# A change to a kernel

A Trainium2 kernel in raw Bass. Each change is traced through the code before it is run; then its result is given, and at the end why.

## The inputs

From the reference program:

~~~python
kernel_name = 'mk_adaln_attn_ffn_d2_seqx_r4_0f3c48'
~~~

The reference program's inputs, by name, type and shape:

~~~text
x: float32 [4, 512, 512]
fside_BxSxS_0: float32 [4, 512, 512]
cond_512: float32 [4, 128]
L0_cond_w: float32 [512]
L0_cond_u: float32 [512]
L0_attn_Wq: float32 [512, 512]
L0_attn_Wk: float32 [512, 512]
L0_attn_Wv: float32 [512, 512]
L0_attn_Wo: float32 [512, 512]
L0_attn_bo: float32 [512]
L0_cond2_w: float32 [512]
L0_cond2_u: float32 [512]
L0_ffn_rg_w: float32 [16, 512]
L0_ffn_ru_w: float32 [16, 512]
L0_ffn_extra_scale: float32 [16]
L0_ffn_extra_bias: float32 [16]
L0_ffn_Wg: float32 [16, 352, 512]
L0_ffn_Wu: float32 [16, 352, 512]
L0_ffn_Wd: float32 [16, 512, 352]
L0_ffn_Sg: float32 [704, 512]
L0_ffn_Su: float32 [704, 512]
L0_ffn_Sd: float32 [512, 704]
L1_cond_w: float32 [512]
L1_cond_u: float32 [512]
L1_attn_conv_w: float32 [512, 1, 4]
L1_attn_conv_b: float32 [512]
L1_attn_xproj_w: float32 [160, 512]
L1_attn_dtproj_w: float32 [512, 128]
L1_attn_dtproj_b: float32 [512]
L1_attn_A_log: float32 [512, 16]
L1_attn_D_skip: float32 [512]
L1_cond2_w: float32 [512]
L1_cond2_u: float32 [512]
L1_ffn_conv_w: float32 [512, 2]
L1_ffn_Wq: float32 [512, 256]
L1_ffn_Wk: float32 [512, 256]
L1_ffn_Wv: float32 [512, 512]
L1_ffn_Wg: float32 [512, 512]
L1_ffn_router_w: float32 [16, 32, 2]
L1_ffn_Wout: float32 [512, 512]
~~~

## The kernel

This version passes the check below. Parts that the changes do not touch are left out, as marked.

~~~python
from contextlib import ExitStack
import concourse.bass as bass
from concourse import mybir
F32 = mybir.dt.float32
I32 = mybir.dt.int32
U32 = mybir.dt.uint32
BF16 = mybir.dt.bfloat16
ALU = mybir.AluOpType
ACT = mybir.ActivationFunctionType
AX = mybir.AxisListType
ZERO = 1
P = 128
NB = 4
T = 512
C = 512
NC = C // P
NT = T // P
NK = NB * NC
NLAYER = 4
HEADS = 16
# ... lines 21 to 25 left out
EPS = 1e-5
E = 16
TOPK = 4
I = 352
# ... lines 30 to 33 left out
WBUF = 3
# ... lines 35 to 41 left out
        self.eng, self.sem, self.base, self.n = eng, sem, 0, 0
# ... lines 43 to 46 left out
    def sync(self):
        self.eng.wait_ge(self.sem, ZERO + self.base + self.n)
# ... lines 49 to 55 left out
def build(nc, io):
    ctx = ExitStack()
    with ctx:
        fresh = []
        def sem(name, stack=None):
            fresh.append((stack or ctx).enter_context(nc.semaphore(name)))
            return fresh[-1]
# ... lines 63 to 67 left out
                def _(sp):
                    for s in fresh:
                        sp.sem_inc(s, ZERO)
            fresh.clear()
        def sb(name, shape, dt=F32, stack=None):
            return (stack or ctx).enter_context(nc.sbuf_tensor(name, shape, dt))
# ... lines 74 to 78 left out
                def _(sp):
                    for s in held:
                        sp.sem_clear(s)
            stack.close()
        X = sb("X", [P, NK * T])
# ... lines 84 to 92 left out
        G_dram = nc.dram_tensor("G_scratch", [NLAYER * NK, P, T], F32, kind="Internal").ap()
# ... lines 94 to 125 left out
        def wkv_vector(dve, m, s, lk, own, euv_here=False, direct=False):
# ... lines 127 to 217 left out
                def _(pool):
                    pool.memset(ones[:], 1.0).then_inc(c_pool, 1)
                    pool.memset(ident[:], 0.0).then_inc(c_pool, 1)
                    pool.wait_ge(c_pool, ZERO + 2)
                    pool.affine_select(out=ident[:], in_=ident[:], compare_op=ALU.not_equal, fill=1.0, base=0,
                                       pattern=[[-1, P]], channel_multiplier=1).then_inc(c_pool, 1)
                    with pool.Fori(0, FIRST // 2) as i:
                        for s in range(2):
                            wkv_gpsimd(pool, i, s)
                @block.tensor
                def _(pe):
                    pe.wait_ge(c_pool, ZERO + 1)
                    pe.wait_ge(c_in, ZERO + 48)
                    pe.matmul(psum[0][:, 0:NB], ones[:], condT[:], start=True, stop=True).then_inc(c_pe, 1)
                @block.scalar
                def _(act):
                    act.wait_ge(c_pe, ZERO + 1)
                    act.activation(tf[:], psum[0][:, 0:NB], ACT.Sigmoid).then_inc(c_act, 1)
                    act.activation(ew[:], wst[:], ACT.Exp).then_inc(c_act, 1)
                    act.wait_ge(c_act, ZERO + 2)
                    act.activation(dcy[:], ew[:], ACT.Exp, scale=-1.0).then_inc(c_act, 1)
                    with act.Fori(0, FIRST // 2) as i:
                        for s in range(2):
                            wkv_scalar(act, i, s)
# ... lines 242 to 277 left out
        attention(nc, io, {**locals(), "sem": stage_sem, "pair": lambda n: [stage_sem(n + "0"), stage_sem(n + "1")]})
# ... lines 279 to 282 left out
def attention(nc, io, g):
    sb, sem, pair, X, ident, psum, G_dram = (g[k] for k in ("sb", "sem", "pair", "X", "ident", "psum", "G_dram"))
    wk_own, banks = g["wk_own"], g["banks"]
    ps_s, ps_t, ps_p, ps_c = psum[0:4], psum[4:6], psum[6], psum[7]
# ... lines 287 to 290 left out
    BUNCH = [[(0, 1, 2, 3)], [(0, 1), (2, 3)], [(0,), (1,), (2,), (3,)], [(0,), (1,), (2,), (3,)]]
# ... lines 292 to 303 left out
    def projected(x):
        b, s = x // ROW, x % ROW
        kind, row, part = [("q", b, 1), ("k", b, 1), ("o", b - 1, 0), ("o", b - 1, 1), ("o", b - 1, 2), ("o", b - 1, 3),
# ... lines 307 to 320 left out
    with ExitStack() as st:
        g["wkv_buffers"](st, "a")
        zeros = sb("zeros", [P, C], stack=st)
        wq, wk, wv, wo = (sb(f"at_w{n}", [P, NC, C], stack=st) for n in "qkvo")
# ... lines 325 to 337 left out
        rb = sb("rb", [P, T], stack=st)
# ... lines 339 to 363 left out
        with nc.Block() as block:
# ... lines 365 to 399 left out
            def _(pool):
                pool.memset(mask[:], 0.0).then_inc(a_mask, 1)
                pool.memset(zeros[:], 0.0).then_inc(a_mask, 1)
                pool.wait_ge(a_mask, ZERO + 2)
                pool.affine_select(out=mask[:], in_=mask[:], compare_op=ALU.is_ge, fill=MASKED, base=0,
                                   pattern=[[-1, P]], channel_multiplier=1).then_inc(a_mask, 1)
                for j in range(TILES):
                    g["wkv_gpsimd"](pool, *tile_at(j)[:2])
            @block.tensor
            def _(pe):
                def product(kind, b, part, out):
                    rc = r[b % 2]
# ... lines 412 to 417 left out
                def project(x):
                    kind, b, part = projected(x)
                    n = use_no[kind, b, part]
                    if n:
                        pe.wait_ge(a_pf, ZERO + n)
                    else:
                        pe.wait_ge(a_hf, ZERO + 1)
                    if kind == "o":
                        if b == 0 and part == 0:
                            pe.wait_ge(a_w[3], ZERO + 16)
                        pe.wait_ge(a_cn, ZERO + b * NHG + NHG)
                    else:
                        pe.wait_ge(a_r, ZERO + b + 1)
                    product(kind, b, part, ps_p[:]).then_inc(a_pr, 1)
# ... lines 432 to 472 left out
                def context(x):
                    grp, qt = x // NT, x % NT
                    b, hg = grp // NHG, grp % NHG
                    last = len(BUNCH[qt]) - 1
# ... lines 477 to 520 left out
            def _(act):
# ... lines 522 to 524 left out
                def evict(x):
                    kind, b, part = projected(x)
                    if kind == "o":
                        return
                    act.wait_ge(a_pr, ZERO + use_no[kind, b, part] + 1)
                    grp = b * NHG + part
                    if kind == "q":
                        act.activation(qT[grp % 2][:], ps_p[:], ACT.Copy, scale=float(DH) ** -0.5).then_inc(a_pf, 1)
                    elif kind == "k":
                        act.activation(kT[grp % 2][:], ps_p[:], ACT.Copy).then_inc(a_pf, 1)
                    else:
                        act.wait_ge(a_pv, ZERO + (b - 1) * ROW)
                        act.activation(v[b % 2][:, part, :], ps_p[:], ACT.Copy).then_inc(a_pf, 1)
# ... lines 538 to 549 left out
                def sigmoid(b):
                    if b >= 2:
                        act.wait_ge(a_pr, ZERO + use_no["k", b - 2, NHG - 1] + 1)
                    act.activation(r[b % 2][:].rearrange("p c t -> p (c t)"), X[:, b * NC * T:(b + 1) * NC * T],
                                   ACT.Sigmoid).then_inc(a_sig, 1)
# ... lines 555 to 565 left out
                def turned(x):
                    for i, heads in enumerate(BUNCH[x % NT]):
                        q, w = turn_no[x, i], slot_no[x, i]
                        if w >= RING:
                            act.wait_ge(a_pv, ZERO + slot_step[w - RING] + 1)
                        act.wait_ge(a_t, ZERO + q + 1)
                        n = len(heads) * (x % NT + 1) * P
                        act.activation(probT[w % RING][:, 0:n], ps_t[q % 2][:, 0:n], ACT.Copy).then_inc(a_te, 1)
# ... lines 574 to 599 left out
            def _(dve):
                own = Steps(dve, wk_own)
                own.n = FIRST * g["WKV_OWN"]
                def gated(b):
                    dve.wait_ge(a_g, ZERO + b * 16 + 16)
                    dve.wait_ge(a_sig, ZERO + b + 1)
                    rc = r[b % 2][:].rearrange("p c t -> p (c t)")
# ... lines 607 to 642 left out
                def add(b, m, bank):
                    xk = X[:, (b * NC + m) * T:(b * NC + m + 1) * T]
                    return dve.scalar_tensor_tensor(xk, bank, bo[:, m:m + 1], xk, ALU.add, ALU.add)
# ... lines 646 to 681 left out
def experts(nc, io, g):
    sb, sem, pair, X, ident, psum, G_dram = (g[k] for k in ("sb", "sem", "pair", "X", "ident", "psum", "G_dram"))
# ... lines 684 to 686 left out
    with ExitStack() as keep:
# ... lines 688 to 713 left out
        with ExitStack() as st:
# ... lines 715 to 726 left out
            before = sb("before", [P, P], stack=st)
# ... lines 728 to 743 left out
            with nc.Block() as block:
                @block.sync
                def _(sp):
# ... lines 747 to 758 left out
                    sp.dma_start(ebias[:], io["ebias"].to_broadcast([P, E])).then_inc(m_in, 16)
                    sp.dma_start(escale[:], io["escale"].to_broadcast([P, E])).then_inc(m_in, 16)
# ... lines 761 to 850 left out
                def _(act):
                    for b in range(NB):
                        if b >= 2:
                            act.wait_ge(m_r, ZERO + b - 1)
                        act.activation(sig[b % 2][:], X[:, b * NC * T:(b + 1) * NC * T], ACT.Sigmoid).then_inc(m_sig, 1)
                    def shared(b, copies):
                        for j, (_, n) in enumerate(SJ):
                            p, m = j % 2, b * (NSJ // 2) + j // 2
                            act.wait_ge(s_gu[p], ZERO + m + 1)
                            act.activation(ssl[p][0:n, :], ps_g[p][0:n, :], ACT.Silu).then_inc(s_sl[p], 1)
                            if copies:
                                act.activation(suu[p][0:n, :], ps_u[p][0:n, :], ACT.Copy).then_inc(s_sl[p], 1)
                    shared(0, True)
                    for t in range(TT):
                        p = t % 2
                        act.wait_ge(m_t[p], ZERO + t // 2 + 1)
                        act.activation(rtok[:, t, :], ps_t[p][:], ACT.Copy).then_inc(m_te[p], 1)
# ... lines 868 to 876 left out
                def _(dve):
# ... lines 878 to 903 left out
                    dve.tensor_tensor(S["s"], S["t0"], over_e(rt1["m"]), ALU.subtract).then_inc(m_d, 1)
# ... lines 905 to 970 left out
        GW, DW = NC * I, len(IJ) * C
        with ExitStack() as st:
            g["wkv_buffers"](st, "b")
            wg = sb("wg", [P, WBUF * GW], stack=st)
# ... lines 975 to 986 left out
            with nc.Block() as block:
                @block.sync
                def _(sp):
                    def load(n, m, q):
                        sp.wait_ge(b_tx[q % 2], ZERO + m)
                        sp.dma_start(xg[q][:], Xe[bass.ds(n * P, P)]).then_inc(b_x[q], 16)
# ... lines 993 to 1020 left out
                    for p in range(2):
                        sp.wait_ge(b_st[p], ZERO + 16 * NBLK // 2)
                        sp.wait_ge(g["wk_store"][p], ZERO + 16 * 2 * NK)
                @block.gpsimd
                def _(pool):
                    def load(e, s, first=False):
# ... lines 1027 to 1048 left out
                def _(pe):
# ... lines 1050 to 1056 left out
                    def gate(n, m, p, par):
# ... lines 1058 to 1107 left out
                def _(act):
# ... lines 1109 to 1112 left out
                    def evict_y(n, m, p):
                        act.wait_ge(b_y, ZERO + n + 1)
                        act.wait_ge(b_st[p], ZERO + m * 16)
                        act.activation(ys[p][:], ps_y[:], ACT.Copy).then_inc(b_ye, 1)
                    def body(i, tiles, first=False, last=False):
                        for q in range(UN):
                            n, m, p = i * UN + q, i * 2 + q // 2, q % 2
                            act.wait_ge(b_gate[p], ZERO + m + 1)
                            act.activation(sl[p][:], ps_g[p][:, 0:I], ACT.Silu).then_inc(b_sl[p], 1)
# ... lines 1122 to 1171 left out
def state_space(nc, io, g):
    sb, sem, pair, X, ident, psum, G_dram = (g[k] for k in ("sb", "sem", "pair", "X", "ident", "psum", "G_dram"))
    C_dram = nc.dram_tensor("C_scratch", [NS, T], F32, kind="Internal").ap()
    RING = 4
    TAPS = 4
# ... lines 1177 to 1198 left out
    SCALED = 2
    quarter = [slice(q * 32, q * 32 + 32) for q in range(P // 32)]
    v_in, v_c, v_sig, v_r, v_wf, v_cst, v_du, v_dl, v_a, v_dg = (
        sem(n) for n in ("v_in", "v_c", "v_sig", "v_r", "v_wf", "v_cst", "v_du", "v_dl", "v_a", "v_dg"))
# ... lines 1203 to 1212 left out
    with ExitStack() as st:
# ... lines 1214 to 1229 left out
        taps = sb("v_taps", [P, NC, TAPS], stack=st)
# ... lines 1231 to 1241 left out
        with nc.Block() as block:
            @block.sync
            def _(sp):
                sp.dma_start(taps[:], io["taps"]).then_inc(v_in, 16)
                sp.dma_start(cvec[:], io["cvec"]).then_inc(v_in, 16)
                sp.dma_start(xw[:], io["xprojT"].rearrange("(c p) n -> p c n", p=P)).then_inc(v_in, 16)
                sp.dma_start(dw[:], io["dtprojT"]).then_inc(v_in, 16)
                sp.dma_start(alog[:], io["alog"]).then_inc(v_in, 16)
# ... lines 1250 to 1267 left out
            def _(pool):
# ... lines 1269 to 1281 left out
                halves = [slice(0, NC // 2), slice(NC // 2, NC)]
                def delta_of(b):
                    pool.wait_ge(v_wf, ZERO + use_no["dl", b, NC - 1] + 1)
                    pool.wait_ge(v_ln, ZERO + b + 1)
                    for part in halves:
                        ins = pool.tensor_tensor(delta[b % 2][:, part, :], relu[:, part, :], delta[b % 2][:, part, :], ALU.add)
                    ins.then_inc(v_dl, 1)
                def product(b):
                    pool.wait_ge(v_dl, ZERO + b + 1)
                    for part in halves:
                        ins = pool.tensor_tensor(du[:, part, :], delta[b % 2][:, part, :], u[b][:, part, :], ALU.mult)
                    ins.then_inc(v_du, 1)
# ... lines 1294 to 1298 left out
                for m in range(ALL):
# ... lines 1300 to 1303 left out
                    for half in range(2):
                        two = slice(half * 2, half * 2 + 2)
                        pool.wait_ge(v_h, ZERO + m * NC + half * 2 + 2)
# ... lines 1307 to 1316 left out
            def _(pe):
# ... lines 1318 to 1332 left out
                def convolve(b, c):
                    pe.wait_ge(v_r, ZERO + b + 1)
                    for j in range(TAPS):
                        for r in range(NC):
                            mm = pe.matmul(ps_w[quarter[r], :], diag[quarter[c], r, j, :],
                                           R[quarter[c], b * NC + r, j:j + T], start=j == 0, stop=j == TAPS - 1)
                    return mm
                def project_dt(b):
                    pe.wait_ge(v_wf, ZERO + use_no["cv", b, NC - 1] + 1)
# ... lines 1342 to 1439 left out
            def _(act):
                def sigmoid(b):
                    act.wait_ge(d_x, ZERO + (b + 1) * NT)
                    if b:
                        act.wait_ge(v_r, ZERO + b)
                    act.activation(sig[:].rearrange("p c t -> p (c t)"), X[:, b * NC * T:(b + 1) * NC * T], ACT.Sigmoid
                                   ).then_inc(v_sig, 1)
# ... lines 1447 to 1450 left out
                def softplus(b, c):
# ... lines 1452 to 1455 left out
                    act.activation(d, ps_w[:], ACT.Abs, bias=cvec[:, 1, c:c + 1]).then_inc(v_soft, 1)
                    act.activation(relu[:, c, :], ps_w[:], ACT.Relu, bias=cvec[:, 1, c:c + 1]).then_inc(v_wf, 1)
                    act.wait_ge(v_soft, ZERO + i * 2 + 1)
                    act.activation(d, d, ACT.Exp, scale=-1.0).then_inc(v_soft, 1)
                def logarithm(b):
                    act.wait_ge(v_soft, ZERO + (b + 1) * NC * 2)
                    act.activation(delta[b % 2][:], delta[b % 2][:], ACT.Ln, bias=1.0).then_inc(v_ln, 1)
# ... lines 1463 to 1488 left out
                def row(b):
                    act.wait_ge(v_wf, ZERO + use_no["du", b, NT - 1] + 1)
                    for n in range(NS):
# ... lines 1492 to 1494 left out
                        for tt in range(SCALED):
                            act.activation(scaled[m % 2][:, tt, :], duT[b % 2][:, tt, :], ACT.Copy,
                                           scale=bT[b % 2][:, tt, n:n + 1])
                        for tt in range(SCALED, NT):
                            ins = act.activation(bd[m % 2][:, tt - SCALED, :], ident[:], ACT.Copy,
                                                 scale=bT[b % 2][:, tt, n:n + 1])
                        ins.then_inc(v_bd, 1)
# ... lines 1502 to 1512 left out
                        if m == 2:
                            sigmoid(NB - 1)
                            act.wait_ge(v_sig, ZERO + NB)
                            act.activation(sig[:], sig[:], ACT.Copy, scale=g["tfs"][:, NB - 1:NB]).then_inc(v_sig, 1)
# ... lines 1517 to 1519 left out
                act.activation(A[:], aexp[:], ACT.Copy, scale=-1.0).then_inc(v_a, 1)
                act.wait_ge(v_a, ZERO + 2)
                sigmoid(0)
                for t in range(TT):
                    for use in FRONT.get(t, []):
                        take(*use)
                    if t == 7:
                        sigmoid(1)
                    elif t == 11:
                        sigmoid(2)
                for b in range(NB):
                    row(b)
            @block.vector
            def _(dve):
                def row_of(b, c):
                    return X[:, (b * NC + c) * T:(b * NC + c + 1) * T]
                def add(t):
                    p, b = t % NT, t // NT
                    at = X[:].rearrange("p (k t) -> p k t", k=NK)[:, b * NC:b * NC + NC, p * P:p * P + P]
                    dve.wait_ge(d_done[p], ZERO + b + 1)
                    dve.tensor_tensor(at, at, ps_y[p][:].rearrange("p (c t) -> p c t", c=NC), ALU.add).then_inc(d_x, 1)
# ... lines 1541 to 1591 left out
                for c in range(NC):
                    for j in range(TAPS):
                        dve.tensor_scalar(diag[:, c, j, :], eye[:], taps[:, c, j:j + 1], None, ALU.mult
# ... lines 1595 to 1597 left out
                for t in range(TT):
# ... lines 1599 to 1605 left out
                    elif t == 9:
                        gated(1)
                    elif t == 12:
                        delta_of(0)
                        product(0)
                    elif t == 13:
                        gated(2)
                for b in range(NB):
                    row(b)
                take(NB - 1)
def linear_attention(nc, io, g):
    sb, sem, pair, X, ident, psum, G_dram = (g[k] for k in ("sb", "sem", "pair", "X", "ident", "psum", "G_dram"))
# ... lines 1618 to 1627 stand in the diff
    with ExitStack() as st:
# ... lines 1629 to 1641 stand in the diff
        oT = sb("f_oT", [P, NC, L * P], stack=st)
# ... lines 1643 to 1698 stand in the diff
                            mm = pe.transpose(ps_t[l % 2][:, c * P:c * P + P], o[:, l, c * P:c * P + P], ident[:])
                        mm.then_inc(f_t[l % 2], 1)
                    for p in range(2):
                        pe.wait_ge(f_te[p], ZERO + t * 2 + 2)
                    for m in range(NC):
                        if t or m >= 2:
                            pe.wait_ge(f_out, ZERO + t * NC + m - 1)
                        for c in range(NC):
# ... lines 1707 to 1718 stand in the diff
                    if t:
                        act.wait_ge(f_cv, ZERO + t * 2 * NC)
                    act.activation(r[:], X[:].rearrange("p (k t) -> p k t", k=NK)[:, :, t * P:t * P + P], ACT.Sigmoid
# ... lines 1722 to 1763 stand in the diff
                    for l in range(L):
# ... lines 1765 to 1779 stand in the diff
                    own.sync()
                def convolve(t):
                    dve.wait_ge(f_g, ZERO + t * 16 + 16)
                    dve.wait_ge(f_sig, ZERO + t + 1)
# ... lines 1784 to 1792 stand in the diff
                    dve.wait_ge(f_cv, ZERO + t * 2 * NC + NC)
                    for c in range(NC):
                        dve.scalar_tensor_tensor(cv[:, NC + c::NC, :], r[:, c:NK - NC:NC, :], taps[:, c, 0:1],
                                                 cv[:, NC + c::NC, :], ALU.mult, ALU.add).then_inc(f_cv, 1)
                def add(t, m):
                    dve.wait_ge(f_w[m % 2], ZERO + t * 2 + m // 2 + 1)
                    if m == 0 and t:
                        dve.wait_ge(f_st, ZERO + t * 16)
# ... lines 1801 to 1881 stand in the diff
    hk = C // 2 // HEADS
    inv = (1.0 / 10000.0 ** (np.arange(0, hk, 2, dtype=np.float32) / hk)).astype(np.float32)
    a = np.arange(NB, dtype=np.float32)[:, None] * inv[None, :]
    return np.stack([np.cos(a), np.sin(a)]).astype(np.float32).reshape(1, -1)
def prepare(inputs):
    import numpy as np
    n = {k: np.asarray(v) for k, v in inputs.items()}
    def tiles(a):
        return np.ascontiguousarray(a.reshape(NB, T, NC, P).transpose(0, 2, 3, 1).reshape(NK, P, T))
    def columns(a):
        return np.ascontiguousarray(a.reshape(-1, P).T)
    inner = np.arange(C).reshape(NC, NC, 32).transpose(1, 0, 2).reshape(C)
    names = ["L0_cond", "L0_cond2", "L1_cond", "L1_cond2"]
    return {
# ... lines 1896 to 1907 left out
        "taps": np.ascontiguousarray(n["L1_attn_conv_w"].reshape(NC, P, 4).transpose(1, 0, 2)),
        "cvec": columns(np.stack([n["L1_attn_conv_b"], n["L1_attn_dtproj_b"], n["L1_attn_D_skip"]])[:, inner]).reshape(P, 3, NC),
        "alog": np.ascontiguousarray(n["L1_attn_A_log"][inner].reshape(NC, P, NS).transpose(1, 0, 2)),
        "Wqk": np.ascontiguousarray(np.concatenate([n["L1_ffn_Wq"], n["L1_ffn_Wk"]], 1)),
        "fWv": n["L1_ffn_Wv"], "fWg": n["L1_ffn_Wg"], "fWout": n["L1_ffn_Wout"],
        "ftaps": np.ascontiguousarray(n["L1_ffn_conv_w"].reshape(NC, P, 2).transpose(1, 0, 2)),
        "fr": np.ascontiguousarray(n["L1_ffn_router_w"].reshape(C, 2).T).reshape(1, 2 * C),
        "cs": rotary(),
# ... lines 1916 to 1919 left out
def kernel(**inputs):
# ... lines 1921 to 1925 left out
    io = {k: nc.dram_tensor("in_" + k, a.shape, mybir.dt.from_np(a.dtype), kind="ExternalInput").ap()
          for k, a in arrays.items()}
    io["out"] = nc.dram_tensor("out", (NK, P, T), F32, kind="ExternalOutput").ap()
    build(nc, io)
    got = run(nc, [{"in_" + k: a for k, a in arrays.items()}], core_ids=[0]).results[0]["out"]
    return np.ascontiguousarray(got.reshape(NB, NC, P, T).transpose(0, 3, 1, 2).reshape(NB, T, C))
~~~

## The check

Each version is built for the chip and then run in the instruction-level simulator with its race detector on. The run must end, and the outputs must be finite and agree with the reference within bounds. A version can fail by a data race, a semaphore race, a deadlock, NaN or inf, wrong values, a read of memory that it has not written, or a refusal by the build. The simulator fills memory that was never written with NaN and refuses most reads of bytes that still belong to an earlier tile.

## Change 1, to the kernel above

~~~diff
--- before.py
+++ after.py
@@ -1618,10 +1618,13 @@
     L = NB
     DK = C // 2
     HK, HV = DK // HEADS, C // HEADS
+    JT = T // P
+    USES = ["d"] + ["v"] * L + ["k"] * L + ["g"] * L
+    ROUTER, VALUES, KEYS, GATES, END = 0, 1, 1 + L, 1 + 2 * L, 1 + 3 * L
     f_in, f_g, f_sig, f_r, f_cv, f_xs, f_own, f_o, f_std, f_sc, f_d, f_st, f_var, f_out = (
         sem(n) for n in ("f_in", "f_g", "f_sig", "f_r", "f_cv", "f_xs", "f_own", "f_o", "f_std", "f_sc", "f_d",
                          "f_st", "f_var", "f_out"))
-    f_p, f_pf = ([sem(f"{n}{j}") for j in range(4)] for n in ("f_p", "f_pf"))
+    f_p, f_pf, f_w2 = (sem(n) for n in ("f_p", "f_pf", "f_w2"))
     f_wt = [sem(f"f_wt{j}") for j in range(4)]
     f_t, f_te, f_w = (pair(n) for n in ("f_t", "f_te", "f_w"))
     g["start"]()
@@ -1629,13 +1632,10 @@
         wqk, wv, wg, wo = (sb(f"f_w{n}", [P, NC, C], stack=st) for n in ("qk", "v", "g", "o"))
         gt = sb("f_gt", [P, NK, P], stack=st)
         r = sb("f_rt", [P, NK, P], stack=st)
-        cv = sb("f_conv", [P, NK, P], stack=st)
-        xs = sb("f_xst", [P, NK, P], stack=st)
-        qk = [sb(f"f_qk{j}", [P, L, 2 * DK], stack=st) for j in range(2)]
-        v = [sb(f"f_v{j}", [P, L, C], stack=st) for j in range(2)]
+        xs = [sb(f"f_xst{j}", [P, NK, P], stack=st) for j in range(2)]
+        qk = [sb(f"f_qk{j}", [P, L, 2 * DK], stack=st) for j in range(3)]
+        v = [sb(f"f_v{j}", [P, L, C], stack=st) for j in range(3)]
         gate = [sb(f"f_gate{j}", [P, L, C], stack=st) for j in range(2)]
-        ra = sb("f_ra", [P, L, 2 * HEADS, HK // 2], stack=st)
-        rb = sb("f_rb", [P, L, 2 * HEADS, HK // 2], stack=st)
         rot = sb("f_rot", [P, L, 2 * HEADS, HK], stack=st)
         vw = sb("f_vw", [P, L, C], stack=st)
         o = sb("f_ot", [P, L, C], stack=st)
@@ -1643,56 +1643,79 @@
         xo = sb("f_xo", [P, NK, P], stack=st)
         cs = sb("f_cs", [P, 2, L, HK // 2], stack=st)
         taps = sb("f_taps", [P, NC, 2], stack=st)
-        rr = sb("f_rr", [P, 2, C], stack=st)
-        rd = sb("f_rd", [P, C], stack=st)
+        w2 = sb("f_w2t", [P, NC, HEADS], stack=st)
         eps = sb("f_eps", [P, 1], stack=st)
+        dd = [sb(f"f_dd{j}", [P, L * HEADS], stack=st) for j in range(3)]
         tiny = {n: sb(f"f_{n}", [P, L * HEADS], stack=st) for n in
-                ("dd", "ad", "sel", "sc_", "cnt", "rc", "fl", "mu", "var_", "std_", "rs")}
-        same = sb("f_same", [P, L, L, HEADS], stack=st)
+                ("ad", "sel", "sc_", "cnt", "rc", "fl", "mu", "var_", "std_", "rs")}
+        earlier = sb("f_earlier", [P, L, L, HEADS], stack=st)
         dots = sb("f_dots", [P, L, L, HEADS], stack=st)
         ps_p, ps_t, ps_w = psum[0:4], psum[4:6], psum[6:8]
-        JT = T // P
+        rr = o[:, 0:2, :]
+        rd = oT[:, 0, :]
+        halves = vw[:].rearrange("p l c -> p (l c)")
+        ra, rb = (halves[:, j * L * DK:(j + 1) * L * DK].rearrange("p (l h d) -> p l h d", l=L, d=HK // 2) for j in range(2))
+        same = vw[:, L - 1, DK:].rearrange("p (l m h) -> p l m h", l=L, m=L)
         with nc.Block() as block:
             @block.sync
             def _(sp):
-                sp.dma_start(taps[:], io["ftaps"]).then_inc(f_in, 16)
-                sp.dma_start(cs[:].rearrange("p a l d -> p (a l d)"), io["cs"].to_broadcast([P, 2 * L * HK // 2])
-                             ).then_inc(f_in, 16)
-                sp.dma_start(rr[:].rearrange("p a c -> p (a c)"), io["fr"].to_broadcast([P, 2 * C])).then_inc(f_in, 16)
                 def load(t):
                     if t:
                         sp.wait_ge(f_r, ZERO + t * L)
                     sp.dma_start(gt[:], G_dram[3 * NK:4 * NK].rearrange("k p t -> p k t")[:, :, t * P:t * P + P]
                                  ).then_inc(f_g, 16)
                 load(0)
-                for i, (w, n) in enumerate(((wqk, "Wqk"), (wv, "fWv"), (wg, "fWg"), (wo, "fWout"))):
+                sp.dma_start(taps[:], io["ftaps"]).then_inc(f_in, 16)
+                sp.dma_start(cs[:].rearrange("p a l d -> p (a l d)"), io["cs"].to_broadcast([P, 2 * L * HK // 2])
+                             ).then_inc(f_in, 16)
+                sp.dma_start(rr.rearrange("p a c -> p (a c)"), io["fr"].to_broadcast([P, 2 * C])).then_inc(f_in, 16)
+                for i, (w, n) in enumerate(((wv, "fWv"), (wqk, "Wqk"), (wg, "fWg"), (wo, "fWout"))):
                     sp.dma_start(w[:], io[n].rearrange("(c p) n -> p c n", p=P)).then_inc(f_wt[i], 16)
-                load(1)
+                for t in range(1, JT):
+                    load(t)
                 for t in range(JT):
-                    if t + 2 < JT:
-                        load(t + 2)
                     sp.wait_ge(f_out, ZERO + t * NC + NC)
                     sp.dma_start(io["out"].rearrange("k p t -> p k t")[:, :, t * P:t * P + P], xo[:]
                                  ).then_inc(f_st, 16)
                 sp.wait_ge(f_st, ZERO + 16 * JT)
+            @block.gpsimd
+            def _(pool):
+                pool.memset(dots[:], 0.0).then_inc(f_w2, 1)
+                pool.memset(earlier[:], 1.0).then_inc(f_w2, 1)
+                for l in range(L - 1):
+                    if l == 0:
+                        pool.wait_ge(f_w2, ZERO + 2)
+                    pool.memset(earlier[:, l, l + 1:, :], 0.0).then_inc(f_w2, 1)
             @block.tensor
             def _(pe):
-                def project(t):
-                    pe.wait_ge(f_xs, ZERO + t + 1)
+                def project(t, first, stop):
+                    if first == 0:
+                        pe.wait_ge(f_xs, ZERO + t + 1)
+                    x = xs[t % 2]
+                    for use in range(first, stop):
+                        i = t * END + use
+                        if t == 0 and use in (ROUTER, VALUES, KEYS, GATES):
+                            if use == ROUTER:
+                                pe.wait_ge(f_w2, ZERO + L + 2)
+                            else:
+                                pe.wait_ge(f_wt[use // L], ZERO + 16)
+                        if i >= 4:
+                            pe.wait_ge(f_pf, ZERO + i - 3)
+                        ps = ps_p[i % 4]
+                        if USES[use] == "d":
+                            for l in range(L):
+                                for c in range(NC):
+                                    mm = pe.matmul(ps[:, l * HEADS:(l + 1) * HEADS], x[:, l * NC + c, :], w2[:, c, :],
+                                                   start=c == 0, stop=c == NC - 1)
+                        else:
+                            w, l = {"v": wv, "k": wqk, "g": wg}[USES[use]], (use - 1) % L
+                            for c in range(NC):
+                                mm = pe.matmul(ps[:], x[:, l * NC + c, :], w[:, c, :], start=c == 0, stop=c == NC - 1)
+                        mm.then_inc(f_p, 1)
+                def output(t):
                     for l in range(L):
-                        for j, w in enumerate((wqk, wv, wg)):
-                            use = l * 3 + j
-                            if not (t or l):
-                                pe.wait_ge(f_wt[j], ZERO + 16)
-                            if t or use >= 4:
-                                pe.wait_ge(f_pf[use % 4], ZERO + t * 3 + use // 4)
-                            for c in range(NC):
-                                mm = pe.matmul(ps_p[use % 4][:], xs[:, l * NC + c, :], w[:, c, :],
-                                               start=c == 0, stop=c == NC - 1)
-                            mm.then_inc(f_p[use % 4], 1)
-                def output(t):
-                    pe.wait_ge(f_o, ZERO + t + 1)
-                    for l in range(L):
+                        if l % 2 == 0:
+                            pe.wait_ge(f_o, ZERO + t * 2 + l // 2 + 1)
                         if t or l >= 2:
                             pe.wait_ge(f_te[l % 2], ZERO + t * 2 + l // 2)
                         for c in range(NC):
@@ -1707,12 +1730,15 @@
                             mm = pe.matmul(ps_w[m % 2][:], wo[:, c, m * P:m * P + P], oT[:, c, :],
                                            start=c == 0, stop=c == NC - 1)
                         mm.then_inc(f_w[m % 2], 1)
-                project(0)
+                project(0, ROUTER, END)
+                project(1, ROUTER, END)
                 pe.wait_ge(f_wt[3], ZERO + 16)
-                for t in range(JT):
-                    if t + 1 < JT:
-                        project(t + 1)
-                    output(t)
+                for t in range(2, JT):
+                    project(t, ROUTER, GATES)
+                    output(t - 2)
+                    project(t, GATES, END)
+                output(JT - 2)
+                output(JT - 1)
             @block.scalar
             def _(act):
                 def sigmoid(t):
@@ -1722,42 +1748,38 @@
                                    ).then_inc(f_sig, 1)
                 def silu(t):
                     act.wait_ge(f_cv, ZERO + (t + 1) * 2 * NC)
-                    act.activation(xs[:], cv[:], ACT.Silu).then_inc(f_xs, 1)
-                def evict(t, use):
-                    l, j = use // 3, use % 3
-                    act.wait_ge(f_p[use % 4], ZERO + t * 3 + use // 4 + 1)
-                    if use == 0 and t >= 2:
-                        act.wait_ge(f_o, ZERO + t - 1)
-                    ps = ps_p[use % 4]
-                    if j == 0:
-                        act.activation(qk[t % 2][:, l, 0:DK], ps[:, 0:DK], ACT.Silu)
-                        ins = act.activation(qk[t % 2][:, l, DK:], ps[:, DK:], ACT.Copy)
-                    elif j == 1:
-                        ins = act.activation(v[t % 2][:, l, :], ps[:], ACT.Copy)
-                    else:
-                        ins = act.activation(gate[t % 2][:, l, :], ps[:], ACT.Silu)
-                    ins.then_inc(f_pf[use % 4], 1)
-                sigmoid(0)
-                silu(0)
-                sigmoid(1)
-                for use in range(3 * L):
-                    evict(0, use)
-                silu(1)
-                for t in range(JT):
-                    for use in range(3 * L):
-                        if t + 1 < JT:
-                            evict(t + 1, use)
-                        if use == 3 and t + 2 < JT:
-                            sigmoid(t + 2)
-                        if use == 5:
-                            act.wait_ge(f_d, ZERO + t * 2 + 1)
-                            act.activation(tiny["sc_"][:], tiny["ad"][:], ACT.Sigmoid).then_inc(f_sc, 1)
-                        if use == 8:
-                            act.wait_ge(f_d, ZERO + t * 2 + 2)
-                            act.activation(vw[:], o[:], ACT.Square).then_inc(f_sc, 1)
-                            act.wait_ge(f_var, ZERO + t + 1)
-                            act.activation(tiny["std_"][:], tiny["var_"][:], ACT.Sqrt, bias=eps[:], scale=1.0 / HV
-                                           ).then_inc(f_std, 1)
+                    act.activation(xs[t % 2][:], xs[t % 2][:], ACT.Silu).then_inc(f_xs, 1)
+                def evict(t, first, stop):
+                    for use in range(first, stop):
+                        i = t * END + use
+                        act.wait_ge(f_p, ZERO + i + 1)
+                        if use == ROUTER and t >= 3:
+                            act.wait_ge(f_o, ZERO + (t - 2) * 2)
+                        if use == GATES and t >= 2:
+                            act.wait_ge(f_o, ZERO + (t - 1) * 2)
+                        ps, l = ps_p[i % 4], (use - 1) % L
+                        if USES[use] == "d":
+                            ins = act.activation(dd[t % 3][:], ps[:, 0:L * HEADS], ACT.Copy)
+                        elif USES[use] == "k":
+                            act.activation(qk[t % 3][:, l, 0:DK], ps[:, 0:DK], ACT.Silu)
+                            ins = act.activation(qk[t % 3][:, l, DK:], ps[:, DK:], ACT.Copy)
+                        elif USES[use] == "v":
+                            ins = act.activation(v[t % 3][:, l, :], ps[:], ACT.Copy)
+                        else:
+                            ins = act.activation(gate[t % 2][:, l, :], ps[:], ACT.Silu)
+                        ins.then_inc(f_pf, 1)
+                def score(t):
+                    act.wait_ge(f_d, ZERO + t * 3 + 1)
+                    act.activation(tiny["sc_"][:], tiny["ad"][:], ACT.Sigmoid).then_inc(f_sc, 1)
+                def squares(t):
+                    for half in range(2):
+                        act.wait_ge(f_d, ZERO + t * 3 + half + 2)
+                        two = slice(half * 2, half * 2 + 2)
+                        act.activation(vw[:, two, :], o[:, two, :], ACT.Square).then_inc(f_sc, 1)
+                    act.wait_ge(f_var, ZERO + t + 1)
+                    act.activation(tiny["std_"][:], tiny["var_"][:], ACT.Sqrt, bias=eps[:], scale=1.0 / HV
+                                   ).then_inc(f_std, 1)
+                def turned(t):
                     if t:
                         for p in range(2):
                             act.wait_ge(f_w[p], ZERO + t * 2)
@@ -1765,15 +1787,40 @@
                         act.wait_ge(f_t[l % 2], ZERO + t * 2 + l // 2 + 1)
                         act.activation(oT[:, :, l * P:l * P + P], ps_t[l % 2][:].rearrange("p (c t) -> p c t", c=NC),
                                        ACT.Copy).then_inc(f_te[l % 2], 1)
-                    if t + 2 < JT:
-                        silu(t + 2)
+                sigmoid(0)
+                silu(0)
+                sigmoid(1)
+                evict(0, ROUTER, VALUES)
+                silu(1)
+                evict(0, VALUES, GATES)
+                score(0)
+                evict(0, GATES, END)
+                sigmoid(2)
+                evict(1, ROUTER, KEYS)
+                silu(2)
+                evict(1, KEYS, KEYS + 2)
+                squares(0)
+                evict(1, KEYS + 2, END)
+                score(1)
+                evict(2, ROUTER, KEYS)
+                sigmoid(3)
+                evict(2, KEYS, GATES)
+                turned(0)
+                silu(3)
+                squares(1)
+                evict(2, GATES, END)
+                score(2)
+                evict(3, ROUTER, GATES)
+                turned(1)
+                squares(2)
+                evict(3, GATES, END)
+                score(3)
+                turned(2)
+                squares(3)
+                turned(3)
             @block.vector
             def _(dve):
                 own = Steps(dve, f_own)
-                dve.wait_ge(f_in, ZERO + 48)
-                own(dve.memset(eps[:], EPS))
-                own(dve.tensor_tensor(rd[:], rr[:, 1, :], rr[:, 0, :], ALU.subtract))
-                own.sync()
                 K = {k: x[:] for k, x in tiny.items()}
                 def do(ins):
                     own(ins)
@@ -1784,9 +1831,12 @@
                     for l in range(L):
                         x, y = r[:, l * NC:(l + 1) * NC, :], gt[:, l * NC:(l + 1) * NC, :]
                         dve.scalar_tensor_tensor(x, x, g["tfs"][:, l:l + 1], y, ALU.mult, ALU.mult).then_inc(f_r, 1)
-                    if t:
-                        dve.wait_ge(f_xs, ZERO + t)
+                    if t >= 2:
+                        dve.wait_ge(f_p, ZERO + (t - 1) * END)
+                    if t == 0:
+                        dve.wait_ge(f_in, ZERO + 48)
                     dve.wait_ge(f_r, ZERO + t * L + L)
+                    cv = xs[t % 2]
                     for c in range(NC):
                         dve.tensor_scalar(cv[:, c::NC, :], r[:, c::NC, :], taps[:, c, 1:2], None, ALU.mult
                                           ).then_inc(f_cv, 1)
@@ -1801,81 +1851,119 @@
                     dve.tensor_tensor(xo[:, m::NC, :],
                                       X[:].rearrange("p (k t) -> p k t", k=NK)[:, m::NC, t * P:t * P + P],
                                       ps_w[m % 2][:].rearrange("p (l t) -> p l t", l=L), ALU.add).then_inc(f_out, 1)
+                def router():
+                    dve.wait_ge(f_in, ZERO + 48)
+                    own(dve.memset(eps[:], EPS))
+                    do(dve.tensor_tensor(rd, rr[:, 1, :], rr[:, 0, :], ALU.subtract))
+                    dve.wait_ge(f_wt[0], ZERO + 16)
+                    do(dve.tensor_tensor(vw[:], wv[:], rd.rearrange("p (o c) -> p o c", o=1).to_broadcast([P, NC, C]),
+                                         ALU.mult))
+                    dve.wait_ge(f_w2, ZERO + L + 1)
+                    dve.tensor_reduce(w2[:].rearrange("p c h -> p (c h)"),
+                                      vw[:].rearrange("p c (h d) -> p (c h) d", d=HV), AX.X, ALU.add).then_inc(f_w2, 1)
                 def attend(t):
-                    V, QK = v[t % 2], qk[t % 2]
-                    for j in range(4):
-                        dve.wait_ge(f_pf[j], ZERO + t * 3 + 3)
-                    do(dve.tensor_tensor(vw[:], V[:], rd[:].rearrange("p (o c) -> p o c", o=1).to_broadcast([P, L, C]),
-                                         ALU.mult))
-                    do(dve.tensor_reduce(K["dd"], vw[:].rearrange("p l (h d) -> p (l h) d", d=HV), AX.X, ALU.add))
-                    own(dve.tensor_scalar(K["sel"], K["dd"], 0.0, None, ALU.is_gt))
-                    dve.scalar_tensor_tensor(K["ad"], K["dd"], -1.0, K["dd"], ALU.mult, ALU.max).then_inc(f_d, 1)
-                    if t:
-                        add(t - 1, 1)
+                    V, QK = v[t % 3], qk[t % 3]
+                    last = t == JT - 1
+                    dve.wait_ge(f_pf, ZERO + t * END + VALUES)
+                    own(dve.tensor_scalar(K["sel"], dd[t % 3][:], 0.0, None, ALU.is_gt))
+                    dve.scalar_tensor_tensor(K["ad"], dd[t % 3][:], -1.0, dd[t % 3][:], ALU.mult, ALU.max).then_inc(f_d, 1)
+                    own.sync()
+                    dve.wait_ge(f_pf, ZERO + t * END + GATES)
                     q4 = QK[:].rearrange("p l (h d) -> p l h d", d=HK)
                     x1, x2 = q4[:, :, :, 0:HK // 2], q4[:, :, :, HK // 2:]
                     cos, sin = (cs[:, a].rearrange("p l (o d) -> p l o d", o=1).to_broadcast([P, L, 2 * HEADS, HK // 2])
                                 for a in range(2))
-                    own(dve.tensor_tensor(ra[:], x1, cos, ALU.mult))
-                    do(dve.tensor_tensor(rb[:], x2, sin, ALU.mult))
-                    do(dve.tensor_tensor(rot[:, :, :, 0:HK // 2], ra[:], rb[:], ALU.subtract))
-                    if t:
-                        add(t - 1, 2)
-                    own(dve.tensor_tensor(ra[:], x2, cos, ALU.mult))
-                    do(dve.tensor_tensor(rb[:], x1, sin, ALU.mult))
-                    do(dve.tensor_tensor(rot[:, :, :, HK // 2:], ra[:], rb[:], ALU.add))
-                    if t:
-                        add(t - 1, 3)
+                    own(dve.tensor_tensor(ra, x1, cos, ALU.mult))
+                    do(dve.tensor_tensor(rb, x2, sin, ALU.mult))
+                    do(dve.tensor_tensor(rot[:, :, :, 0:HK // 2], ra, rb, ALU.subtract))
+                    own(dve.tensor_tensor(ra, x2, cos, ALU.mult))
+                    do(dve.tensor_tensor(rb, x1, sin, ALU.mult))
+                    do(dve.tensor_tensor(rot[:, :, :, HK // 2:], ra, rb, ALU.add))
                     sel = K["sel"].rearrange("p (l h) -> p l h", l=L)
+                    do(dve.tensor_tensor(same, K["sel"].rearrange("p (o l h) -> p o l h", o=1, l=L)
+                                         .to_broadcast([P, L, L, HEADS]),
+                                         K["sel"].rearrange("p (l o h) -> p l o h", l=L, o=1)
+                                         .to_broadcast([P, L, L, HEADS]), ALU.is_equal))
+                    do(dve.tensor_tensor(same, same, earlier[:], ALU.mult))
+                    do(dve.tensor_reduce(K["cnt"], same.rearrange("p l m h -> p l h m"), AX.X, ALU.add))
+                    own(dve.reciprocal(K["rc"], K["cnt"]))
+                    if t >= 2:
+                        add(t - 2, 2)
+                        add(t - 2, 3)
                     for l in range(L):
                         n = l + 1
                         ql = rot[:, l:l + 1, 0:HEADS, :].rearrange("p o h d -> p o (h d)").to_broadcast([P, n, DK])
                         km = rot[:, 0:n, HEADS:, :].rearrange("p m h d -> p m (h d)")
-                        own(dve.tensor_tensor(same[:, l, 0:n, :], sel[:, 0:n, :],
-                                              sel[:, l:l + 1, :].to_broadcast([P, n, HEADS]), ALU.is_equal))
                         do(dve.tensor_tensor(vw[:, 0:n, 0:DK], km, ql, ALU.mult))
-                        own(dve.tensor_reduce(K["cnt"].rearrange("p (l h) -> p l h", l=L)[:, l, :],
-                                              same[:, l, 0:n, :].rearrange("p m h -> p h m"), AX.X, ALU.add))
                         do(dve.tensor_reduce(dots[:, l, 0:n, :], vw[:, 0:n, 0:DK].rearrange("p m (h d) -> p m h d", d=HK),
                                              AX.X, ALU.add))
-                        own(dve.tensor_tensor(dots[:, l, 0:n, :], dots[:, l, 0:n, :], same[:, l, 0:n, :], ALU.mult))
-                    do(dve.reciprocal(K["rc"], K["cnt"]))
-                    dve.wait_ge(f_sc, ZERO + t * 2 + 1)
+                    do(dve.tensor_tensor(dots[:], dots[:], same, ALU.mult))
+                    dve.wait_ge(f_sc, ZERO + t * 3 + 1)
                     do(dve.scalar_tensor_tensor(K["fl"], K["sc_"], float(HK) ** -0.5, K["rc"], ALU.mult, ALU.mult))
-                    fl = K["fl"].rearrange("p (l h) -> p l h", l=L)
+                    do(dve.tensor_tensor(dots[:], dots[:], K["fl"].rearrange("p (l o h) -> p l o h", l=L, o=1)
+                                         .to_broadcast([P, L, L, HEADS]), ALU.mult))
+                    if t + 2 < JT:
+                        convolve(t + 2)
                     if t:
                         for p in range(2):
                             dve.wait_ge(f_t[p], ZERO + t * 2)
-                    for l in range(L):
-                        n = l + 1
-                        do(dve.tensor_tensor(dots[:, l, 0:n, :], dots[:, l, 0:n, :],
-                                             fl[:, l:l + 1, :].to_broadcast([P, n, HEADS]), ALU.mult))
-                        do(dve.tensor_tensor(vw[:, 0:n, :].rearrange("p m (h d) -> p m h d", d=HV),
-                                             V[:, 0:n, :].rearrange("p m (h d) -> p m h d", d=HV),
-                                             dots[:, l, 0:n, :].rearrange("p m (h o) -> p m h o", o=1)
-                                             .to_broadcast([P, n, HEADS, HV]), ALU.mult))
-                        do(dve.tensor_reduce(o[:, l, :], vw[:, 0:n, :].rearrange("p m c -> p c m"), AX.X, ALU.add))
-                    o3 = o[:].rearrange("p l (h d) -> p (l h) d", d=HV)
-                    def wide(a):
-                        return a.rearrange("p (n o) -> p n o", o=1).to_broadcast([P, L * HEADS, HV])
-                    do(dve.tensor_reduce(K["mu"], o3, AX.X, ALU.add))
+                    def weighed(out, l, m):
+                        n = m.stop - m.start
+                        return dve.tensor_tensor(out.rearrange("p m (h d) -> p m h d", d=HV),
+                                                 V[:, m, :].rearrange("p m (h d) -> p m h d", d=HV),
+                                                 dots[:, l, m, :].rearrange("p m (h o) -> p m h o", o=1)
+                                                 .to_broadcast([P, n, HEADS, HV]), ALU.mult)
+                    own(weighed(o[:, 0:1, :], 0, slice(0, 1)))
+                    do(weighed(vw[:, 0:2, :], 1, slice(0, 2)))
+                    do(dve.tensor_tensor(o[:, 1, :], vw[:, 0, :], vw[:, 1, :], ALU.add))
+                    do(weighed(vw[:, 0:3, :], 2, slice(0, 3)))
+                    do(dve.tensor_tensor(vw[:, 0, :], vw[:, 0, :], vw[:, 1, :], ALU.add))
+                    do(dve.tensor_tensor(o[:, 2, :], vw[:, 0, :], vw[:, 2, :], ALU.add))
+                    do(weighed(vw[:], 3, slice(0, 4)))
+                    do(dve.tensor_tensor(vw[:, 0:2, :], vw[:, 0:2, :], vw[:, 2:4, :], ALU.add))
+                    do(dve.tensor_tensor(o[:, 3, :], vw[:, 0, :], vw[:, 1, :], ALU.add))
+                    if last:
+                        add(t - 1, 0)
+                    def wide(a, half):
+                        n = L * HEADS // 2
+                        return a[:, half * n:(half + 1) * n].rearrange("p (n o) -> p n o", o=1).to_broadcast([P, n, HV])
+                    def part(a, half):
+                        return a[:, half * 2:half * 2 + 2, :].rearrange("p l (h d) -> p (l h) d", d=HV)
+                    some = [slice(half * L * HEADS // 2, (half + 1) * L * HEADS // 2) for half in range(2)]
+                    for half in range(2):
+                        own(dve.tensor_reduce(K["mu"][:, some[half]], part(o, half), AX.X, ALU.add))
+                    own.sync()
                     do(dve.tensor_scalar(K["mu"], K["mu"], 1.0 / HV, None, ALU.mult))
-                    dve.tensor_tensor(o3, o3, wide(K["mu"]), ALU.subtract).then_inc(f_d, 1)
-                    dve.wait_ge(f_sc, ZERO + t * 2 + 2)
-                    dve.tensor_reduce(K["var_"], vw[:].rearrange("p l (h d) -> p (l h) d", d=HV), AX.X, ALU.add
-                                      ).then_inc(f_var, 1)
+                    for half in range(2):
+                        dve.tensor_tensor(part(o, half), part(o, half), wide(K["mu"], half), ALU.subtract).then_inc(f_d, 1)
+                    if last:
+                        add(t - 1, 1)
+                    for half in range(2):
+                        dve.wait_ge(f_sc, ZERO + t * 3 + half + 2)
+                        ins = dve.tensor_reduce(K["var_"][:, some[half]], part(vw, half), AX.X, ALU.add)
+                        if half:
+                            ins.then_inc(f_var, 1)
+                        else:
+                            own(ins)
+                    if last:
+                        add(t - 1, 2)
+                    dve.wait_ge(f_pf, ZERO + (t + 1) * END)
+                    do(dve.tensor_tensor(o[:], o[:], gate[t % 2][:], ALU.mult))
+                    if last:
+                        add(t - 1, 3)
                     dve.wait_ge(f_std, ZERO + t + 1)
                     do(dve.reciprocal(K["rs"], K["std_"]))
-                    do(dve.tensor_tensor(o3, o3, wide(K["rs"]), ALU.mult))
-                    dve.tensor_tensor(o[:], o[:], gate[t % 2][:], ALU.mult).then_inc(f_o, 1)
+                    for half in range(2):
+                        dve.tensor_tensor(part(o, half), part(o, half), wide(K["rs"], half), ALU.mult).then_inc(f_o, 1)
+                    if t and not last:
+                        add(t - 1, 0)
+                        add(t - 1, 1)
                 convolve(0)
+                router()
                 convolve(1)
                 for t in range(JT):
                     attend(t)
-                    if t + 2 < JT:
-                        convolve(t + 2)
-                    add(t, 0)
-                for m in range(1, NC):
+                for m in range(NC):
                     add(JT - 1, m)
 def rotary():
     import numpy as np
~~~

### Trace

1. Hunks in order.
 - Setup: `USES`, `END` = 13; `f_p`, `f_pf` become single semaphores, and `f_w2` is new.
 - Buffers: `cv`, `ra`, `rb`, `rr`, `rd`, `same` lose their own memory. `xs` has 2 slots, `qk`, `v`, `dd` have 3; `w2` and `earlier` are new. `rr` lies in `o`, `rd` in `oT`, and `ra`, `rb`, `same` in `vw`.
 - Sync: DMA order changes.
 - GpSimd: new memsets of `dots` and `earlier`.
 - PE: `project` covers 13 uses over banks 0-3; `output` trails by two tiles.
 - ScalarE: hand-written schedule.
 - VectorE: `router`, an in-place convolution, `attend` in halves, moved `add` calls.

2. Does the space fit? With L=4, NK=16 and DK=256, per partition: X 32768, four weights 32768, `gt` and `r` 16384, `xs` 16384, `qk` 24576, `v` 24576, `gate` 16384, `rot` 8192, and `vw`, `o`, `oT`, `xo` 32768. That makes 204800. Adding `cs` 256, `taps` 32, `w2` 256, `eps` 4, `dd` 768, ten tiny tiles 2560, `earlier` 1024 and `dots` 1024 gives 210724. The Trainium skill gives about 208 KiB usable, about 212,800 bytes, which leaves about 2,100. `ident` takes 512, and `ones` perhaps another 512. The other global tiles stand in left-out lines, so the total cannot be closed. Growth over the passing version is under 3 KiB. No overflow is shown.

3. Does `f_w2` count right? GpSimd gives 1 + 1 + 3 = 5 = L+1. `router` waits for 5, and its last reduce makes 6 = L+2, which PE awaits. GpSimd's own wait for 2 can be met only by its two memsets, since VectorE adds after 5. The wait precedes the overwrites of `earlier`. `dots` and `earlier` are ready before `attend`.

4. Are the weights named right? `f_wt[use // L]`: use 1 gives 0 (`wv`), 5 gives 1 (`wqk`), 9 gives 2 (`wg`), matching the DMA order. `router` also waits for `f_wt[0]` before it reads `wv`. `w2[p,c,h]` is the sum over d of `wv*rd`, so x·w2 equals the old per-head sum.

5. PSUM rotation: `f_pf >= i - 3` before use i means that use i-4 is evicted. i=4 needs 1, i=26 needs 23, i=51 needs 48. In the router bank, four 16-column groups run one after another, each starting once the previous is finished. The Trainium skill says `first_mm` clears bits, not data, so the finished columns stand.

6. Is `xs` overwritten early? `convolve(2)` writes `xs[0]` after `f_p >= 13`, so every matmul of tile 0 is done, and PE had itself waited on `silu(0)`. `convolve(3)` waits for 26. `silu(t)` waits for `f_cv` (t+1)*8. The in-place use is ordered.

7. Triple buffers: tile 3 reuses slot 0. `evict(3, ROUTER)` waits for `f_o >= 2`, the end of `attend(0)`. `gate[0]` for tile 2 waits for 2 and `gate[1]` for tile 3 waits for 4. All follow the last reader.

8. Aliases. `rr` in `o` is read by a synced subtract. `rd` in `oT` is consumed in `router`, and `turned(0)` comes after `f_o` of `attend(0)`. In `vw`, `ra` is 0..1023, `rb` is 1024..2047 and `same` is 1792..2047. `same` is written only after the synced last read of `rb`. Do the products `vw[:, 0:n, 0:DK]` hit `same`? The last row spans 1536..1791, so no. `same` is read last in `dots * same`, before `weighed(vw...)`, and each of these steps syncs.

9. Stale parts of `dots`: the full-tile multiplies read m > l. Those elements were zeroed by GpSimd, and are then only multiplied by finite values. `same * earlier` also zeroes them for `cnt`, whose minimum is 1, since l always equals itself.

10. Halves: `f_d` gains 3 per tile (`ad`, two subtracts), and the waits are t*3+1, +2, +3. `f_sc` gains 3 likewise. `squares` half 0 writes `vw` rows 0-1 after the synced last read of `vw`. The first `var_` half increments only `f_own`, while ScalarE waits on the second half's `f_var`. The Trainium skill calls the VectorE queue strict FIFO with a flush between ops, and the later op's completion stands for both. `o * gate` follows the subtract through `f_d`, ScalarE and `f_sc`, so the read-after-write has a semaphore path. The next tile's writes to `vw` follow `f_std`, which follows `f_var`.

11. Deadlock, first trips. `router` precedes `convolve(1)`, so `evict(0, ROUTER)` before `silu(1)` can finish. `attend(0)` needs `score(0)`, then runs `convolve(2)`, which needs `sigmoid(2)` and `f_p` 13; ScalarE reaches `sigmoid(2)` after `evict(0, GATES, END)`. `silu(2)` and `squares(0)` follow.

12. Middle trip. `attend(1)` needs `sigmoid(3)`, reached after `evict(2, ROUTER, KEYS)`, which needs `silu(2)`. Its `f_t >= 2` needs `output(0)` and `turned(0)`. PE then stalls at m=2 on `f_out >= 1`, which comes from `add(0,0)` at the end of `attend(1)`. That end needs `f_pf >= 26`, `silu(3)` and `squares(1)`, none of which needs the stalled PE. Then `project(2, GATES, END)` feeds `evict` and `score(2)`, while `attend(2)` issues `add(0,2)` and `add(0,3)`.

13. Last trip. `output(2)` at m=0,1 needs `f_out` 7 and 8, given by `add(1,2)` and `add(1,3)` early in `attend(3)`. `turned(2)` precedes `squares(3)`. `add(2,0)` needs `f_w[0] >= 5` and `f_st >= 32`; both arrive. `output(3)` at m=0 needs 11, from `add(2,2)`. The final adds reach 16. `xo` is guarded by `f_st` at m=0 of every tile after the first. `load(t)` waits for `f_r` t*4, after the previous read of `gt`, so increments of `f_g` do not mix.

14. Operands: could `tensor_reduce(K["cnt"], same "p l h m")` be refused? The output is a flat [P,64] and the reduced input is [P,4,16]. The counts agree; whether the builder demands equal rank is not shown. GpSimd touches SBUF only, and the VectorE adds read at most one PSUM operand.

15. Numerics: the router sign now comes from x·w2 with another rounding order. Only values within rounding of zero could flip, which is unlikely over 32768 decisions.

16. Forecast: no ordering fault follows from the printed lines. The riskiest access is `same` inside `vw`, closed by the disjoint columns 1792..2047 and the synced `dots * same`. The remaining risks are the tight SBUF total and the flat `cnt` output. A pass is expected.

Verdict before the run: it passes the check (chance of passing: 77 in 100).

### Result

The version passed the check. It also gave the right result on a Trainium2 chip.

## Why change 1 passed

A near version failed with a data race:

~~~text
RaceCondition: Single-core race (core 0)
READ(f_taps) without proper synchronization with prior op WRITE(f_taps) that updates f_in to 17, but this READ only waited on f_in >= 0. The prior op is SDMA packets on HWDGE queue of SP (qSPDynamicHW) engines 0,1,2,3,4,5,6,7,8,9,10,11,12,13,14,15 (#409 on engine 0).
Prior Instruction I-15795 :  SP DMACopy out=[dt.float32@f_taps_set:[[8, 128], [1, 8]]] in=[dt.float32@in_ftaps_set:[[8, 128], [1, 8]]] queue=qSPDynamicHW mode=Copy oob_is_err=True cce_op=AluOpType.bypass single_packet=False ant_dge_precooked=True  update:S[f_in]+=16
[cut]
~~~

From that version to this one:

~~~diff
--- before.py
+++ after.py
@@ -1672,8 +1672,7 @@
                 for i, (w, n) in enumerate(((wv, "fWv"), (wqk, "Wqk"), (wg, "fWg"), (wo, "fWout"))):
                     sp.dma_start(w[:], io[n].rearrange("(c p) n -> p c n", p=P)).then_inc(f_wt[i], 16)
-                load(1)
+                for t in range(1, JT):
+                    load(t)
                 for t in range(JT):
-                    if t + 2 < JT:
-                        load(t + 2)
                     sp.wait_ge(f_out, ZERO + t * NC + NC)
                     sp.dma_start(io["out"].rearrange("k p t -> p k t")[:, :, t * P:t * P + P], xo[:]
@@ -1835,4 +1834,6 @@
                     if t >= 2:
                         dve.wait_ge(f_p, ZERO + (t - 1) * END)
+                    if t == 0:
+                        dve.wait_ge(f_in, ZERO + 48)
                     dve.wait_ge(f_r, ZERO + t * L + L)
                     cv = xs[t % 2]
~~~

The change reorders VectorE's start. The earlier kernel opened that queue with `dve.wait_ge(f_in, ZERO + 48)`, which also covered the taps. Now `convolve(0)` runs before `router()`, whose own `f_in` wait comes too late to cover the first `taps[:, c, 1:2]`. The other waits in `convolve(0)`, on `f_g`, `f_sig` and `f_r`, do not cover the DMA into `taps`: `load(0)` is now issued ahead of it and signals only `f_g`.

The line that closes this is `if t == 0:` with `dve.wait_ge(f_in, ZERO + 48)`. Three DMAs add 16 each, so 48 means that taps, `cs` and `rr` have all landed. Later convolutions follow it on the same queue.

The near version lacks those two lines. Its message names a read of `f_taps` against the DMA that updates `f_in` to 17 (`ZERO` + 16), with the read having waited only on `f_in >= 0`. That fits the first convolution; the message does not print the reading instruction.

The deciding rule, that a read must be ordered after the completion of the DMA that wrote its bytes, comes from the message and from the Trainium skill's DMA page. The reused memory holds as well: `same` starts at column 1792, past the products' last column 1791, and is consumed before `weighed` refills `vw`.

The trace in hindsight. The forecast was right. The slot, alias and deadlock steps, 5 to 13, carried the forecast and recount correctly. The trace never examined the place the near version broke: step 1 lists neither the removed opening `f_in` wait nor the new one in `convolve`, and no step asks who protects `taps` before `convolve(0)`. Step 10's point that "the later op's completion stands for both" rests on the strict FIFO queue and ScalarE's wait on `f_var`, not on the flush; the Trainium skill warns that VectorE's flush is not a visibility fence. Step 2 left the total open because of left-out lines, and step 14 left the flat `cnt` output open; the build and run settle both. The right result settles step 15's rounding worry for the inputs used.

To carry over. When setup work with a shared DMA wait is moved later on an engine's queue, list every buffer that wait covered and find, for each, a wait before its new first read.
